# Gated MLP with per-batch low-rank adapters, residual, and output projection

A Trainium2 kernel in raw Bass, and a series of changes to it. Each change is traced through the code, then its result is given.

The kernel runs two halves of four batches, 1024 tokens each, and in each half walks ten blocks of 256 hidden features and a last block of 192. SP loads weights, tokens and adapters into four `raw` slots (the down A matrices into `Ad_raw`); Vector transposes each weight, token or adapter item there into a `turned` slot, Scalar writes its high part to its home, and GpSimd (Vector for the even x items) writes the remainder as the low part. PE builds each product from high and low parts in four PSUM tensors, Scalar and Vector form the gated activations, and Vector adds the down products into `acc`. The sum then returns to `X`, PE applies `w_out` and its adapter, Vector transposes the result into `stage`, and Scalar stores it. Semaphores whose targets are computed from the half, the block and the item number order the engines.

## The inputs

The reference program's inputs, by name, type and shape:

~~~text
x: float32 [8, 256, 1024]
itok_B_2_6: int32 [8]
itok_B_1_7: int32 [8]
L0_cond_W_gate: float32 [2752, 1024]
L0_cond_W_up: float32 [2752, 1024]
L0_cond_W_down: float32 [1024, 2752]
L0_cond_A_gate: float32 [1, 16, 16, 1024]
L0_cond_B_gate: float32 [1, 16, 2752, 16]
L0_cond_A_up: float32 [1, 16, 16, 1024]
L0_cond_B_up: float32 [1, 16, 2752, 16]
L0_cond_A_down: float32 [1, 16, 16, 2752]
L0_cond_B_down: float32 [1, 16, 1024, 16]
L1_cond_weight: float32 [1024, 1024]
L1_cond_bias: float32 [1024]
L1_cond_lora_a_weights: float32 [8, 16, 1024]
L1_cond_lora_b_weights: float32 [8, 1024, 16]
L1_cond_scaling_factors: float32 [8]
~~~

## The kernel

This version passes the check below. Parts that the changes do not touch are left out, as marked.

~~~python
from contextlib import ExitStack
import concourse.bass as bass
from concourse import mybir
F32 = mybir.dt.float32
F32R = mybir.dt.float32r
ACT = mybir.ActivationFunctionType
ALU = mybir.AluOpType
P = 128
Q = 32
NQ = P // Q
RAW = 4
TURNED = 2
START = 2
BEFORE, AFTER = "before", "after"
class Tally:
    def __init__(self, before, body, after, turns):
        self.before, self.body, self.turns = before, body, turns
        self.total = before + turns * body + after
    def at(self, h, s, n):
        if s is BEFORE:
            return h * self.total + n
        if s is AFTER:
            return h * self.total + (self.before + self.turns * self.body + n)
        return h * self.total + s * self.body + (self.before + n)
def build(nc, x, l0_index, l1_index, w_gate, w_up, w_down, a_gate, b_gate, a_up, b_up, a_down, b_down,
          w_out, bias_in, a_out, b_out, scale_in, out):
    NB, NS, H = x.shape
    F = w_gate.shape[0]
    R = a_gate.shape[2]
    HALVES = 2
    BH = NB // HALVES
    T = BH * NS
    TT = 512
    NT = T // TT
    KT = H // P
    HQ = H // NQ
    FB = 256
    TURNS = F // FB - 1
    HC = P // 2
    ADDS = KT + 1
    assert (NS, TT, 2 * R, F % FB, F // FB) == (256, 2 * NS, Q, P + HC, 10)
    assert l0_index.shape[0] == NB and NT == 2 and KT == 8
    tokens = x.rearrange("b s h -> (b s) h")
    out_tokens = out.rearrange("b s h -> (b s) h")
    with ExitStack() as ctx:
        def sbuf(name, shape, dtype=F32):
            return ctx.enter_context(nc.sbuf_tensor(name, shape, dtype))
        def sem(name):
            return ctx.enter_context(nc.semaphore(name))
        X = sbuf("X", [P, 2, KT, T], F32R)
        acc = sbuf("acc", [P, ADDS, T])
        act = sbuf("act", [P, 2, 2, T], F32R)
        Wd = sbuf("Wd", [P, 2, 2, KT, P], F32R)
        Wk = [sbuf(f"Wk{j}", [P, 2, KT, P], F32R) for j in range(2)]
        raw = [sbuf(f"raw{j}", [P, 1024]) for j in range(RAW)]
        turned = [sbuf(f"turned{j}", [P, 1024]) for j in range(TURNED)]
        work = [sbuf(f"work{j}", [P, T]) for j in range(2)]
        Bf = sbuf("Bf", [96, 2, 2, 2, P], F32R)
        Ad_raw = sbuf("Ad_raw", [2 * Q, FB])
        Ad_turned = sbuf("Ad_turned", [P, 2, 2, Q])
        Ad = sbuf("Ad", [P, 2, 2, 2, Q], F32R)
        Tm = [sbuf(f"Tm{j}", [96, T], F32R) for j in range(2)]
        stage = [sbuf(f"stage{j}", [P, 16, 64]) for j in range(2)]
        zeros = sbuf("zeros", [96, 2, HC])
        bias = sbuf("bias", [P, KT])
        scale_row = sbuf("scale_row", [Q, BH])
        pick = sbuf("pick", [Q, BH])
        pick_half = sbuf("pick_half", [Q, BH])
        pick_scale = sbuf("pick_scale", [Q, BH])
        ps = [ctx.enter_context(nc.psum_tensor(f"ps{j}", [P, T], F32)) for j in range(4)]
        raw_full = [sem(f"raw_full{j}") for j in range(RAW)]
        turned_full = [sem(f"turned_full{j}") for j in range(TURNED)]
        hi_full = [sem(f"hi_full{j}") for j in range(TURNED)]
        lo_full = [sem(f"lo_full{j}") for j in range(TURNED)]
        wk_used = [[sem(f"wk_used{j}{g}") for g in range(2)] for j in range(2)]
        ad_loaded, ad_turned, ad_hi, ad_full = (sem(n) for n in ("ad_loaded", "ad_turned", "ad_hi", "ad_full"))
        unit_done = [[sem(f"unit_done{w}{c}") for c in range(2)] for w in range(2)]
        silu_done = [sem(f"silu_done{c}") for c in range(2)]
        mult_done = [sem(f"mult_done{c}") for c in range(2)]
        act_hi = [sem(f"act_hi{c}") for c in range(2)]
        act_full = [sem(f"act_full{c}") for c in range(2)]
        t_copied, t_summed, t_masked, t_hi, t_full = (sem(n) for n in (
            "t_copied", "t_summed", "t_masked", "t_hi", "t_full"))
        down_done, down_added = sem("down_done"), sem("down_added")
        a_products = sem("a_products")
        down_t = sem("down_t")
        acc_set, x1_hi = sem("acc_set"), sem("x1_hi")
        x1_full = [sem(f"x1_full{j}") for j in range(2)]
        out_done, out_added, out_turned = (sem(n) for n in ("out_done", "out_added", "out_turned"))
        out_stored = [sem(f"out_stored{m}") for m in range(2)]
        bias_loaded, pick_set, pick_ready, zeros_set = (sem(n) for n in (
            "bias_loaded", "pick_set", "pick_ready", "zeros_set"))
        BLOCKS = TURNS + 2
        ITEMS_BEFORE, TURN_ITEMS, ITEMS_AFTER = 16, 8, 24
        FIRST_ITEMS = ["G", "x0", "x1", "U", "Agu0", "x2", "x3", "Agu1", "x4", "x5", "x6", "Bg", "x7", "Bu"]
        X_AT = [FIRST_ITEMS.index(f"x{i}") for i in range(8)]
        AGU = [FIRST_ITEMS.index(f"Agu{p}") for p in range(NT)]
        AL = 12
        DMAS = 4
        CHUNKS = [2 * BLOCKS, 2 * BLOCKS - 1]
        WK_USED = [CHUNKS[0] + KT // 2, CHUNKS[1] + 1 + KT // 2]
        DOWNS = BLOCKS * ADDS
        A_PRODUCTS = NT + 1
        T_PARTS = 4 * NT
        GATE_T, UP_T, DOWN_T, OUT_T = ([2 * p + w + 1 for p in range(NT)] if w < 2 else
                                       [2 * w + p + 1 for p in range(NT)] for w in range(4))
        def in_ring(ring, h, s, n):
            return n % ring, Tally(ITEMS_BEFORE // ring, TURN_ITEMS // ring, ITEMS_AFTER // ring, TURNS).at(
                h, s, n // ring)
        def turned_at(h, s, n):
            return in_ring(TURNED, h, s, n)
        def by_vector(n, item):
            return item[0] == "x" and int(item[1]) % 2 == 0
        def item_full(eng, h, s, n, granules=2):
            j, before = turned_at(h, s, n)
            eng.wait_ge(lo_full[j], START + before * 2 + granules)
        def down_pair(b, i):
            if isinstance(b, int) and b == BLOCKS - 1:
                return (3 + i) % 4
            return 3 - i % 2
        def out_pair(k):
            return (k + 1) % 4
        block = ctx.enter_context(nc.Block())
        @block.sync
        def _(sp):
            with sp.Fori(0, HALVES) as h:
                def indices(table, rows):
                    flat = table.rearrange("(o n) -> o n", o=1)
                    return [sp.value_load(flat[:, bass.ds(h * BH + b, 1)], min_val=0, max_val=rows - 1)
                            for b in range(BH)]
                def slot(s, n):
                    last = n - RAW
                    if s is BEFORE and last < 0:
                        for j in range(TURNED):
                            sp.wait_ge(turned_full[j], START + turned_at(h, BEFORE, 0)[1])
                    else:
                        j, before = turned_at(h, s, last)
                        sp.wait_ge(turned_full[j], START + before + 1)
                    return raw[n % RAW], raw_full[n % RAW]
                def load_rows(s, n, w, group, step, nq):
                    buf, full = slot(s, n)
                    rows = w.rearrange("(g i) m -> i g m", i=Q)
                    for c in range(NQ):
                        sp.dma_start(buf[c * Q:(c + 1) * Q, 0:nq * HQ].rearrange("i (q m) -> i q m", q=nq),
                                     rows[:, bass.ds(group, nq, step), c * HQ:(c + 1) * HQ]).then_inc(full, 16)
                def load_down(s, n, e, b):
                    buf, full = slot(s, n)
                    rows = w_down.rearrange("(g i) f -> i g f", i=Q)
                    for q in range(NQ):
                        sp.dma_start(buf[q * Q:(q + 1) * Q, :].rearrange("i (g f) -> i g f", f=2 * Q),
                                     rows[:, 16 * e:16 * e + 16, bass.ds(b * FB + q * 2 * Q, 2 * Q)]
                                     ).then_inc(full, 16)
                def load_last_down(n, c):
                    buf, full = slot(AFTER, n)
                    rows = w_down.rearrange("(g i) f -> i g f", i=Q)
                    for q in range(NQ):
                        first = (BLOCKS - 1) * FB + c * P + (q % 2 if c else q) * Q
                        sp.dma_start(buf[q * Q:(q + 1) * Q, :].rearrange("i (g f) -> i g f", f=Q),
                                     rows[:, :, first:first + Q]).then_inc(full, 16)
                def load_b(s, n, b_all, f0, each):
                    buf, full = slot(s, n)
                    for b in range(BH):
                        src = b_all[0, bass.ds(l0[b], 1), bass.ds(f0, Q * each), :]
                        sp.dma_start(buf[0:Q, b * 128:b * 128 + each * R],
                                     src.rearrange("o (i j) r -> (o i) (j r)", i=Q)).then_inc(full, 16)
                def load_b_pair(s, n, b_all, index, p):
                    buf, full = slot(s, n)
                    for b in range(2):
                        src = b_all[bass.ds(index[2 * p + b], 1), :, :].rearrange("o (i j) r -> (o i) (j r)", i=Q)
                        for m in range(2):
                            sp.dma_start(buf[0:Q, b * 512 + m * 256:b * 512 + (m + 1) * 256],
                                         src[:, m * 256:(m + 1) * 256]).then_inc(full, 16)
                def load_a(s, n, parts):
                    buf, full = slot(s, n)
                    for g, (a_all, index) in enumerate(parts):
                        sp.dma_start(buf[g * R:(g + 1) * R, :],
                                     a_all[bass.ds(index, 1), :, :].rearrange("o r m -> (o r) m")
                                     ).then_inc(full, 16)
                def load_ad(b, features):
                    for i in range(BH):
                        src = a_down[0, bass.ds(l0[i], 1), :, bass.ds(b * FB, features)]
                        sp.dma_start(Ad_raw[i * R:(i + 1) * R, 0:features],
                                     src.rearrange("o r m -> (o r) m")).then_inc(ad_loaded, 16)
                def load_turn(s, b, last=False):
                    load_down(s, 0, 0, b)
                    load_down(s, 1, 1, b)
                    sp.wait_ge(ad_turned, START + h * BLOCKS + b)
                    load_ad(b, FB)
                    first = (b + 1) * (FB // Q)
                    second, step, nq, each = (first + 4, 1, 2, 6) if last else (first + 1, 2, NQ, 8)
                    load_rows(s, 2, w_gate, first, step, NQ)
                    load_b(s, 3, b_gate, (b + 1) * FB, each)
                    load_rows(s, 4, w_up, first, step, NQ)
                    load_b(s, 5, b_up, (b + 1) * FB, each)
                    load_rows(s, 6, w_gate, second, step, nq)
                    load_rows(s, 7, w_up, second, step, nq)
                def load_x(n):
                    first_col, first_token = n // 4 * 128, n % 4 * 256
                    buf, full = slot(BEFORE, X_AT[n])
                    for c in range(NQ):
                        col = c * HQ + first_col
                        src = tokens[bass.ds(h * T + first_token, 256), col:col + 128]
                        sp.dma_start(buf[c * Q:(c + 1) * Q, :].rearrange("i (t m) -> i t m", t=8),
                                     src.rearrange("(t i) m -> i t m", i=Q)).then_inc(full, 16)
                def load_agu(p):
                    load_a(BEFORE, AGU[p], [(a, l0[2 * p + b]) for a in (a_gate[0], a_up[0]) for b in range(2)])
                load_rows(BEFORE, 0, w_gate, 0, 2, NQ)
                load_x(0)
                load_x(1)
                load_rows(BEFORE, 3, w_up, 0, 2, NQ)
                l0 = indices(l0_index, a_gate.shape[1])
                load_agu(0)
                load_x(2)
                load_x(3)
                load_agu(1)
                load_x(4)
                load_x(5)
                load_x(6)
                load_b(BEFORE, 11, b_gate, 0, 8)
                load_x(7)
                load_b(BEFORE, 13, b_up, 0, 8)
                load_rows(BEFORE, 14, w_gate, 1, 2, NQ)
                load_rows(BEFORE, 15, w_up, 1, 2, NQ)
                with sp.Fori(0, TURNS) as s:
                    load_turn(s, s)
                load_turn(AFTER, TURNS, last=True)
                l1 = indices(l1_index, a_out.shape[0])
                load_last_down(8, 0)
                load_last_down(9, 1)
                load_b_pair(AFTER, 10, b_down[0], l0, 0)
                load_b_pair(AFTER, 11, b_down[0], l0, 1)
                load_a(AFTER, AL, [(a_out, l1[b]) for b in range(BH)])
                sp.wait_ge(ad_turned, START + h * BLOCKS + (BLOCKS - 1))
                buf, full = slot(AFTER, 13)
                load_ad(BLOCKS - 1, P + HC)
                for b in range(BH):
                    factor = scale_in.rearrange("(n o) -> n o", o=1)[bass.ds(l1[b], 1), :]
                    sp.dma_start(buf[0:Q, b:b + 1], factor.to_broadcast([Q, 1]),
                                 allow_slow_non_contiguous=True).then_inc(full, 16)
                for k in range(KT):
                    if k == 2:
                        load_b_pair(AFTER, 16, b_out, l1, 0)
                        load_b_pair(AFTER, 17, b_out, l1, 1)
                    load_rows(AFTER, 14 + k + (2 if k >= 2 else 0), w_out, k, KT, NQ)
        def places(item, g, j, last=False, k_out=0):
            src, ks = turned[j], slice(4 * g, 4 * g + 4)
# ... lines 247 to 288 left out
        def _(act_eng):
# ... lines 290 to 293 left out
            with eng.Fori(0, HALVES) as h:
# ... lines 295 to 319 left out
                def hi(s, n, item, at=0, last_b=False):
                    j, before = turned_at(h, s, n)
                    eng.wait_ge(turned_full[j], START + before + 1)
                    for g in range(2):
                        home_free(item, g, at)
                        src, homes, _ = places(item, g, j, last_b, at)
                        if last_b and g:
                            w = "gu".index(item[1])
                            nc.scalar.activation(Bf[:, w, g, :, (1 - w) * HC:(2 - w) * HC], zeros[:, :, :], ACT.Copy)
                        for home in homes:
                            last = nc.scalar.activation(home, src, ACT.Copy)
                        last.then_inc(hi_full[j], 1)
                def silu(c, b, m=P):
                    eng.wait_ge(unit_done[0][c], START + h * BLOCKS + b + 1)
                    if m < P:
                        eng.wait_ge(unit_done[1][c], START + h * BLOCKS + b + 1)
                    eng.wait_ge(act_full[c], START + h * BLOCKS + b)
                    eng.wait_ge(t_full, h * T_PARTS + 2 * NT)
                    nc.scalar.activation(work[c][0:m, :], ps[2 * c][0:m, :], ACT.Silu).then_inc(silu_done[c], 1)
                def act_high(c, b, m=P):
                    eng.wait_ge(mult_done[c], START + h * BLOCKS + b + 1)
                    eng.wait_ge(down_done, START + h * DOWNS + b * ADDS)
                    nc.scalar.activation(act[0:m, c, 0, :], work[c][0:m, :], ACT.Copy).then_inc(act_hi[c], 1)
                def ad_high(b):
                    eng.wait_ge(ad_turned, START + h * BLOCKS + b + 1)
                    eng.wait_ge(down_done, START + h * DOWNS + b * ADDS)
                    nc.scalar.activation(Ad[:, :, :, 0, :], Ad_turned[:, :, :, :], ACT.Copy).then_inc(ad_hi, 1)
                def t_copy(src, w, p):
                    ts = slice(p * TT, (p + 1) * TT)
                    nc.scalar.activation(work[w][0:Q, ts], src[:, ts], ACT.Copy).then_inc(t_copied, 1)
                def t_high(w, p, part):
                    ts = slice(p * TT, (p + 1) * TT)
                    eng.wait_ge(t_masked, h * T_PARTS + part)
                    nc.scalar.activation(Tm[w][0:Q, ts], work[w][0:Q, ts], ACT.Copy)
                    nc.scalar.activation(Tm[w][2 * Q:3 * Q, ts], work[w][0:Q, ts], ACT.Copy).then_inc(t_hi, 1)
                def turn(s, b, last=False):
                    act_high(0, b)
                    hi(s, 0, "D0", b)
                    hi(s, 1, "D1", b)
                    ad_high(b)
                    hi(s, 2, "G", 2 * b + 2)
                    silu(1, b)
                    hi(s, 3, "Bg", b + 1, last)
                    hi(s, 4, "U", 2 * b + 2)
                    act_high(1, b)
                    hi(s, 5, "Bu", b + 1, last)
                    silu(0, b + 1)
                    hi(s, 6, "Gh" if last else "G", 2 * b + 3)
                    hi(s, 7, "Uh" if last else "U", 2 * b + 3)
                for n, item in enumerate(FIRST_ITEMS):
                    hi(BEFORE, n, item)
                for p in range(NT):
                    eng.wait_ge(a_products, h * A_PRODUCTS + (p + 1))
                    t_copy(ps[2][Q:2 * Q, :], 0, p)
                    t_copy(ps[2][3 * Q:4 * Q, :], 1, p)
                for p in range(NT):
                    t_high(0, p, GATE_T[p])
                    t_high(1, p, UP_T[p])
                silu(0, 0)
                hi(BEFORE, 14, "G", 1)
                hi(BEFORE, 15, "U", 1)
                with eng.Fori(0, TURNS) as s:
                    turn(s, s)
                turn(AFTER, TURNS, last=True)
# ... lines 384 to 392 left out
                eng.wait_ge(down_t, h + 1)
                t_copy(acc[Q:2 * Q, KT, :], 1, 0)
                eng.wait_ge(down_added, START + h * DOWNS + ((BLOCKS - 1) * ADDS + 1))
                t_copy(acc[Q:2 * Q, KT, :], 1, 1)
                for p in range(NT):
                    t_high(1, p, DOWN_T[p])
                for k in range(KT):
# ... lines 400 to 403 left out
                    eng.wait_ge(down_added, START + h * DOWNS + (BLOCKS - 1) * ADDS + 2 + k)
                    nc.scalar.activation(X[:, 0, k, :], acc[:, k, :], ACT.Copy).then_inc(x1_hi, 1)
                hi(AFTER, 14, "O", 0)
                eng.wait_ge(a_products, h * A_PRODUCTS + NT + 1)
# ... lines 408 to 415 left out
                def store(pair):
                    for m in range(2):
                        eng.wait_ge(out_turned, START + h * KT + (2 * pair + m + 1))
                        for q in range(NQ):
                            col = q * HQ + pair * 2 * Q
                            rows = out_tokens[bass.ds(h * T + m * TT, TT), col:col + 2 * Q]
                            eng.dma_start(rows.rearrange("(t i) m -> i t m", i=Q),
                                          stage[m][q * Q:(q + 1) * Q, :, :]).then_inc(out_stored[m], 16)
                for k in range(KT):
                    if k + 2 < KT:
# ... lines 426 to 428 left out
            for m in range(2):
                eng.wait_ge(out_stored[m], START + HALVES * (KT // 2) * NQ * 16)
        @block.gpsimd
        def _(eng):
            for sem_ in (*lo_full, ad_full):
                eng.sem_inc(sem_, START)
            for q in range(NQ):
                eng.dma_start(bias[q * Q:(q + 1) * Q, :],
                              bias_in.rearrange("(q k i) -> q i k", q=NQ, k=KT)[q],
                              allow_slow_non_contiguous=True).then_inc(bias_loaded, 16)
            eng.memset(zeros[:, :, :], 0.0).then_inc(zeros_set, 1)
            eng.memset(pick[:, :], 1.0).then_inc(pick_set, 1)
            eng.wait_ge(pick_set, 1)
            parity = pick[:, :].rearrange("p (w b) -> p w b", b=2)
            eng.affine_select(out=parity[:, :, 0], in_=parity[:, :, 0], compare_op=ALU.is_ge, fill=0.0,
                              base=R - 1, pattern=[[0, 2]], channel_multiplier=-1).then_inc(pick_set, 1)
            eng.affine_select(out=parity[:, :, 1], in_=parity[:, :, 1], compare_op=ALU.is_ge, fill=0.0,
                              base=-R, pattern=[[0, 2]], channel_multiplier=1).then_inc(pick_set, 1)
            eng.wait_ge(pick_set, 3)
            nc.gpsimd.tensor_scalar(pick_half[:, :], pick[:, :], 0.5, None, ALU.mult).then_inc(pick_ready, 1)
            with eng.Fori(0, HALVES) as h:
                def lo(s, n, item, at=0, last_b=False):
                    j, before = turned_at(h, s, n)
                    across = item[0] == "B"
                    if across:
                        item_full(eng, h, s, n - 1)
                        if item == "Bd0":
                            eng.wait_ge(ad_full, START + h * BLOCKS + BLOCKS)
                    for g in range(2):
                        eng.wait_ge(hi_full[j], before * 2 + (g + 1))
                        src, homes, home = places(item, g, j, last_b, at)
                        if item == "scale":
                            nc.gpsimd.tensor_tensor(home, homes[0], pick[:, 2 * g:2 * g + 2],
                                                    ALU.mult).then_inc(lo_full[j], 1)
                        else:
                            nc.gpsimd.tensor_tensor(home, src, homes[0].bitcast(F32),
                                                    ALU.subtract).then_inc(lo_full[j], 1)
                        if across:
                            item_full(eng, h, s, n, granules=g + 1)
                def ad_low(b):
                    eng.wait_ge(ad_hi, h * BLOCKS + b + 1)
                    nc.gpsimd.tensor_tensor(Ad[:, :, :, 1, :], Ad_turned[:, :, :, :],
                                            Ad[:, :, :, 0, :].bitcast(F32), ALU.subtract).then_inc(ad_full, 1)
                def x1_low(k):
                    eng.wait_ge(x1_hi, h * KT + k + 1)
                    nc.gpsimd.tensor_tensor(X[:, 1, k, :], acc[:, k, :], X[:, 0, k, :].bitcast(F32),
                                            ALU.subtract).then_inc(x1_full[0], 1)
                def acc_start(ks):
                    for k in ks:
                        nc.gpsimd.tensor_tensor(acc[:, k, :], X[:, 0, k, :].bitcast(F32),
                                                X[:, 1, k, :].bitcast(F32), ALU.add).then_inc(acc_set, 1)
                def turn(s, b, last=False):
                    lo(s, 0, "D0")
                    lo(s, 1, "D1")
                    ad_low(b)
                    for n, item in enumerate(("G", "Bg", "U", "Bu", "Gh" if last else "G", "Uh" if last else "U")):
                        lo(s, 2 + n, item, last_b=last)
# ... lines 486 to 516 left out
        def _(eng):
            for sem_ in (*turned_full, ad_turned, *act_full, *mult_done, down_added, out_turned, out_added):
                eng.sem_inc(sem_, START)
            with eng.Fori(0, HALVES) as h:
                def turn_item(s, n, item, nq=NQ):
                    j, before = turned_at(h, s, n)
                    jr, loaded = in_ring(RAW, h, s, n)
                    eng.wait_ge(raw_full[jr], (loaded + 1) * (DMAS * 16))
                    eng.wait_ge(lo_full[j], START + before * 2)
                    src, dst = raw[jr], turned[j]
                    if item in ("G", "U", "Gh", "Uh", "O"):
                        last = nc.vector.transpose(
                            dst[:, 0:KT * nq * Q].rearrange("p (k q i) -> p k q i", k=KT, q=nq),
                            src[:, 0:nq * HQ].rearrange("p (q k i) -> p k q i", q=nq, k=KT))
                    elif item in ("Agu0", "Agu1", "Al"):
                        for w in range(2):
                            for q in range(NQ):
                                last = nc.vector.transpose(
                                    dst[q * Q:(q + 1) * Q, 0:512].rearrange(
                                        "p (k w i) -> p k w i", k=KT, w=2)[:, :, w, :],
                                    src[w * Q:(w + 1) * Q, q * HQ:(q + 1) * HQ].rearrange(
                                        "p (k i) -> p k i", k=KT))
                    elif item[0] == "x":
                        last = nc.vector.transpose(dst[:, :].rearrange("p (k t i) -> p k t i", k=4, t=8),
                                                   src[:, :].rearrange("p (t k i) -> p k t i", t=8, k=4))
                    elif item in ("Dc0", "Dc1"):
                        last = nc.vector.transpose(dst[:, :], src[:, :])
                    elif item in ("D0", "D1"):
                        last = nc.vector.transpose(
                            dst[:, :].rearrange("p (c g i) -> p c g i", c=2, g=16),
                            src[:, :].rearrange("p (g c i) -> p c g i", g=16, c=2))
                    elif item in ("Bg", "Bu"):
                        each = 2 * nq
                        for w in range(NT):
                            last = nc.vector.transpose(
                                dst[0:Q, w * FB:w * FB + Q * each].rearrange("p (i j) -> p j i", j=each),
                                src[0:Q, w * FB:(w + 1) * FB].rearrange("p (b j r) -> p j b r", b=2, r=R)[
                                    :, 0:each, :, :])
                    elif item == "scale":
                        last = nc.vector.tensor_copy(dst[0:Q, 0:BH], src[0:Q, 0:BH])
                    else:
                        last = nc.vector.transpose(
                            dst[0:Q, :].rearrange("p (i j) -> p j i", j=Q),
                            src[0:Q, :].rearrange("p (b j r) -> p j b r", b=2, r=R))
                    last.then_inc(turned_full[j], 1)
                def item_low(n, item):
                    j, before = turned_at(h, BEFORE, n)
                    for g in range(2):
                        eng.wait_ge(hi_full[j], before * 2 + (g + 1))
                        src, homes, home = places(item, g, j)
                        nc.vector.tensor_tensor(home, src, homes[0].bitcast(F32), ALU.subtract
                                                ).then_inc(lo_full[j], 1)
                def turn_ad(b, last=False):
                    eng.wait_ge(ad_loaded, (h * BLOCKS + b + 1) * BH * 16)
                    eng.wait_ge(ad_full, START + h * BLOCKS + b)
                    for w in range(NT):
# ... lines 573 to 578 left out
                def multiply(c, b, up, m=P):
                    eng.wait_ge(unit_done[1][c], START + h * BLOCKS + b + 1)
                    eng.wait_ge(silu_done[c], START + h * BLOCKS + b + 1)
                    nc.vector.tensor_tensor(work[c][0:m, :], work[c][0:m, :], up, ALU.mult
                                            ).then_inc(mult_done[c], 1)
                def act_low(c, b):
                    eng.wait_ge(act_hi[c], h * BLOCKS + b + 1)
                    nc.vector.tensor_tensor(act[:, c, 1, :], work[c][:, :], act[:, c, 0, :].bitcast(F32),
                                            ALU.subtract).then_inc(act_full[c], 1)
                def t_sum(src, w, p, part, factors):
                    one = work[w][0:Q, p * TT:(p + 1) * TT]
                    eng.wait_ge(t_copied, h * T_PARTS + part)
                    nc.vector.tensor_tensor(one, one, src[:, p * TT:(p + 1) * TT], ALU.add).then_inc(t_summed, 1)
                    eng.wait_ge(t_summed, h * T_PARTS + part)
                    one = one.rearrange("p (b t) -> p b t", b=2)
                    nc.vector.tensor_tensor(one, one, factors[:, 2 * p:2 * p + 2].unsqueeze(2).to_broadcast([Q, 2, NS]),
                                            ALU.mult).then_inc(t_masked, 1)
                def t_low(w, p, part):
                    ts = slice(p * TT, (p + 1) * TT)
                    eng.wait_ge(t_hi, h * T_PARTS + part)
                    nc.vector.tensor_tensor(Tm[w][Q:2 * Q, ts], work[w][0:Q, ts], Tm[w][0:Q, ts].bitcast(F32),
                                            ALU.subtract).then_inc(t_full, 1)
                def x1_low(k):
                    eng.wait_ge(x1_hi, h * KT + k + 1)
                    nc.vector.tensor_tensor(X[:, 1, k, :], acc[:, k, :], X[:, 0, k, :].bitcast(F32),
                                            ALU.subtract).then_inc(x1_full[1], 1)
                def add_down(b, i):
                    base = h * DOWNS + b * ADDS
                    pair = down_pair(b, i)
                    eng.wait_ge(down_done, START + base + i + 1)
                    dst = acc[0:2 * Q, KT, :] if i == 0 else acc[:, i - 1, :]
                    src = ps[pair][0:2 * Q, :] if i == 0 else ps[pair][:, :]
                    nc.vector.tensor_tensor(dst, dst, src, ALU.add).then_inc(down_added, 1)
                def turn(s, b, last=False):
# ... lines 613 to 616 left out
                    turn_item(s, 2, "G")
                    turn_item(s, 3, "Bg", 3 if last else NQ)
                    turn_item(s, 4, "U")
                    multiply(1, b, ps[3][:, :])
                    act_low(1, b)
                    turn_item(s, 5, "Bu", 3 if last else NQ)
                    turn_item(s, 6, "Gh" if last else "G", 2 if last else NQ)
                    turn_item(s, 7, "Uh" if last else "U", 2 if last else NQ)
                    multiply(0, b + 1, ps[1][:, :])
                    eng.wait_ge(down_added, START + h * DOWNS + b * ADDS)
                    eng.wait_ge(acc_set, h * (KT + 1) + (KT + 1))
                    for i in range(ADDS):
                        add_down(b, i)
                for n, item in enumerate(FIRST_ITEMS):
                    turn_item(BEFORE, n, item)
                    if n and by_vector(n - 1, FIRST_ITEMS[n - 1]):
                        item_low(n - 1, FIRST_ITEMS[n - 1])
                eng.wait_ge(pick_ready, 1)
                for p in range(NT):
                    t_sum(ps[2][0:Q, :], 0, p, GATE_T[p], pick_half)
                    t_sum(ps[2][2 * Q:3 * Q, :], 1, p, UP_T[p], pick_half)
                for p in range(NT):
                    t_low(0, p, GATE_T[p])
                    t_low(1, p, UP_T[p])
                turn_item(BEFORE, 14, "G")
                turn_item(BEFORE, 15, "U")
                nc.vector.memset(acc[0:2 * Q, KT, :], 0.0).then_inc(acc_set, 1)
                multiply(0, 0, ps[1][:, :])
                with eng.Fori(0, TURNS) as s:
                    turn(s, s)
                turn(AFTER, TURNS, last=True)
                b = BLOCKS - 1
                act_low(0, b)
                turn_item(AFTER, 8, "Dc0")
                turn_item(AFTER, 9, "Dc1")
                turn_ad(b, last=True)
                turn_item(AFTER, 10, "Bd0")
                turn_item(AFTER, 11, "Bd1")
                multiply(1, b, ps[2][HC:P, :], HC)
                eng.wait_ge(act_hi[1], h * BLOCKS + b + 1)
                nc.vector.tensor_tensor(act[HC:P, 1, 0, :], work[1][0:HC, :], act[0:HC, 1, 0, :].bitcast(F32),
                                        ALU.subtract).then_inc(act_full[1], 1)
                eng.wait_ge(down_added, START + h * DOWNS + b * ADDS)
                eng.wait_ge(down_done, START + h * DOWNS + b * ADDS + 1)
                for p in range(NT):
                    part = acc[0:2 * Q, KT, p * TT:(p + 1) * TT]
                    nc.vector.tensor_tensor(part, part, ps[down_pair(b, 0)][0:2 * Q, p * TT:(p + 1) * TT],
                                            ALU.add).then_inc((down_t, down_added)[p], 1)
                for p in range(NT):
                    t_sum(acc[0:Q, KT, :], 1, p, DOWN_T[p], pick_half)
                for p in range(NT):
                    t_low(1, p, DOWN_T[p])
# ... lines 669 to 683 left out
                turn_item(AFTER, 19, "O")
                eng.wait_ge(bias_loaded, NQ * 16)
                for k in range(KT):
                    if k + 4 < KT:
                        turn_item(AFTER, 20 + k, "O")
                    for p in range(NT):
# ... lines 690 to 694 left out
                        if k % 2:
                            eng.wait_ge(out_added, START + out_count)
                            eng.wait_ge(out_stored[p], START + h * (KT // 2 * NQ * 16) + k // 2 * (NQ * 16))
                            nc.vector.transpose(
                                stage[p][:, :, :].rearrange("p t (k i) -> p t k i", k=2),
# ... lines 700 to 702 left out
        def _(eng):
            for sem_ in (*wk_used[0], *wk_used[1], *unit_done[0], *unit_done[1], down_done, out_done):
                eng.sem_inc(sem_, START)
            with eng.Fori(0, HALVES) as h:
                def matmul(dst, stationary, moving, start=False, stop=False):
                    return nc.tensor.matmul(dst, stationary, moving, start=start, stop=stop)
                def tok(p):
                    return slice(p * TT, (p + 1) * TT)
                def three(dst, w_hi, w_lo, moving, start=False, stop=False, pairs=range(NT)):
                    for p in pairs:
                        matmul(dst[:, tok(p)], w_hi, moving[0][:, tok(p)], start=start)
# ... lines 714 to 717 left out
                    return last
                def tiles(dst, j, ks, pairs=range(NT), stop=False):
                    for k in ks:
                        last = three(dst, Wk[j][:, 0, k, :], Wk[j][:, 1, k, :], [X[:, 0, k, :], X[:, 1, k, :]],
                                     start=(k == 0), stop=(stop and k == KT - 1), pairs=pairs)
                    return last
                def over_width(dst, j, items):
                    for g in range(2):
                        for item in items:
                            item_full(eng, h, *item, granules=g + 1)
                        tiles(dst, j, range(4 * g, 4 * g + 4)).then_inc(wk_used[j][g], 1)
                def adapter(dst, stationary, moving, p, stop=True):
                    return matmul(dst[:, tok(p)], stationary, moving[:, tok(p)], stop=stop)
                def adapters(dst, w, c, parts, stop=True):
                    for p in range(NT):
                        eng.wait_ge(t_full, h * T_PARTS + parts[p])
                        last = adapter(dst, Bf[:, w, c, p, :], Tm[w], p, stop)
                    last.then_inc(unit_done[w][c], 1)
# ... lines 736 to 753 left out
                def down_tile(dst, k, c, stop=False):
                    return three(dst, Wd[:, c, 0, k, :], Wd[:, c, 1, k, :], [act[:, c, 0, :], act[:, c, 1, :]],
                                 start=(c == 0), stop=stop)
                def down_tile_half(dst, k):
                    for p in range(NT):
                        matmul(dst[:, tok(p)], Wd[:, 1, 0, k, :], act[:, 1, 0, tok(p)])
                    for p in range(NT):
                        matmul(dst[:, tok(p)], Wd[0:HC, 1, 1, k, :], act[0:HC, 1, 0, tok(p)])
                def turn(s, b, last=False):
# ... lines 763 to 766 left out
                    eng.wait_ge(ad_full, START + h * BLOCKS + b + 1)
                    item_full(eng, h, s, 0)
                    item_full(eng, h, s, 1)
                    for i in range(ADDS):
                        dst = ps[down_pair(b, i)]
                        if i < 2:
                            eng.wait_ge((mult_done, silu_done)[i][1], START + h * BLOCKS + b + 1)
                        else:
                            eng.wait_ge(down_added, START + h * DOWNS + b * ADDS + (i - 1))
                        for c in range(2):
                            done = (a_down(dst, c, False, c == 1) if i == 0 else
                                    down_tile(dst, i - 1, c, stop=(c == 1)))
                        done.then_inc(down_done, 1)
                def a_gate_up(p, kq):
                    item_full(eng, h, BEFORE, AGU[p], granules=kq + 1)
                    for k in range(4 * kq, 4 * kq + 4):
                        for l in range(2):
                            last = matmul(ps[2][:, tok(p)], Wd[:, 1, p, k, :], X[:, l, k, tok(p)],
                                          start=(k == 0 and l == 0), stop=(k == KT - 1 and l == 1))
                    return last
                def x_loaded(p, kq):
                    for n in X_AT[4 * kq + 2 * p:4 * kq + 2 * p + 2]:
                        item_full(eng, h, BEFORE, n)
                def first_unit(w, p, kq):
                    item_full(eng, h, BEFORE, (0, 3)[w], granules=kq + 1)
                    return tiles(ps[w], w, range(4 * kq, 4 * kq + 4), pairs=[p])
                eng.wait_ge(out_added, START + h * KT * NT)
                for p in range(NT):
                    x_loaded(p, 0)
                    for w in range(2):
                        last = first_unit(w, p, 0)
                        if p == NT - 1:
                            last.then_inc(wk_used[w][0], 1)
                    a_gate_up(p, 0)
                for p in range(NT):
                    x_loaded(p, 1)
                    a_gate_up(p, 1).then_inc(a_products, 1)
                    last = first_unit(0, p, 1)
                last.then_inc(wk_used[0][1], 1)
                for p in range(NT):
                    last = first_unit(1, p, 1)
                last.then_inc(wk_used[1][1], 1)
                for w in range(2):
                    item_full(eng, h, BEFORE, (11, 13)[w])
                    adapters(ps[w], w, 0, (GATE_T, UP_T)[w])
                with eng.Fori(0, TURNS) as s:
                    turn(s, s)
                turn(AFTER, TURNS)
# ... lines 815 to 821 left out
                eng.wait_ge(ad_full, START + h * BLOCKS + BLOCKS)
                item_full(eng, h, AFTER, 8)
                item_full(eng, h, AFTER, 9)
                eng.wait_ge(down_added, START + base)
                a_down(ps[3], 0, False, False)
# ... lines 827 to 887 left out
_INS = ["x", "itok_B_2_6", "itok_B_1_7", "L0_cond_W_gate", "L0_cond_W_up", "L0_cond_W_down",
# ... lines 889 to 891 left out
_OUTS = [((8, 256, 1024), "float32")]
def kernel(**inputs):
# ... lines 894 to 899 left out
    for name in _INS:
        a = _np.ascontiguousarray(inputs[name])
        arrays[f"in_{name}_dram"] = a
        args.append(nc.dram_tensor(f"in_{name}_dram", a.shape, _mybir.dt.from_np(a.dtype), kind="ExternalInput").ap())
    for i, (shape, dtype) in enumerate(_OUTS):
        dt = _mybir.dt.from_np(_np.dtype(dtype))
        args.append(nc.dram_tensor(f"out_{i}_dram", shape, dt, kind="ExternalOutput").ap())
# ... lines 907 to 910 left out
~~~

## The check

Each version is built for the chip and then run in the instruction-level simulator with its race detector on. The run must end, and the outputs must be finite and agree with the reference within bounds. A version can fail by a data race (a PSUM bank conflict among them), a semaphore race, a deadlock, NaN or inf, wrong values, a read of memory that it has not written, or a refusal by the build. The simulator fills memory that was never written with NaN and refuses most reads of bytes that still belong to an earlier tile.

## Change 1, to the kernel above

~~~diff
--- before.py
+++ after.py
@@ -9,7 +9,7 @@
 Q = 32
 NQ = P // Q
 RAW = 4
-TURNED = 2
+TURNED = 4
 START = 2
 BEFORE, AFTER = "before", "after"
 class Tally:
@@ -60,7 +60,8 @@
         Ad_turned = sbuf("Ad_turned", [P, 2, 2, Q])
         Ad = sbuf("Ad", [P, 2, 2, 2, Q], F32R)
         Tm = [sbuf(f"Tm{j}", [96, T], F32R) for j in range(2)]
-        stage = [sbuf(f"stage{j}", [P, 16, 64]) for j in range(2)]
+        stage = [part.rearrange("p (t m) -> p t m", m=2 * Q) for part in (work[1][:, :], acc[:, KT, :])]
+        indices = sbuf("indices", [1, 2 * NB], mybir.dt.int32)
         zeros = sbuf("zeros", [96, 2, HC])
         bias = sbuf("bias", [P, KT])
         scale_row = sbuf("scale_row", [Q, BH])
@@ -88,6 +89,7 @@
         x1_full = [sem(f"x1_full{j}") for j in range(2)]
         out_done, out_added, out_turned = (sem(n) for n in ("out_done", "out_added", "out_turned"))
         out_stored = [sem(f"out_stored{m}") for m in range(2)]
+        indices_loaded = sem("indices_loaded")
         bias_loaded, pick_set, pick_ready, zeros_set = (sem(n) for n in (
             "bias_loaded", "pick_set", "pick_ready", "zeros_set"))
         BLOCKS = TURNS + 2
@@ -123,11 +125,13 @@
         block = ctx.enter_context(nc.Block())
         @block.sync
         def _(sp):
+            for n, table in enumerate((l0_index, l1_index)):
+                sp.dma_start(indices[:, n * NB:(n + 1) * NB], table.rearrange("(o n) -> o n", o=1)
+                             ).then_inc(indices_loaded, 16)
             with sp.Fori(0, HALVES) as h:
-                def indices(table, rows):
-                    flat = table.rearrange("(o n) -> o n", o=1)
-                    return [sp.value_load(flat[:, bass.ds(h * BH + b, 1)], min_val=0, max_val=rows - 1)
-                            for b in range(BH)]
+                def batch_indices(table, rows):
+                    return [sp.value_load(indices[:, bass.ds(h * BH + (table * NB + b), 1)], min_val=0,
+                                          max_val=rows - 1) for b in range(BH)]
                 def slot(s, n):
                     last = n - RAW
                     if s is BEFORE and last < 0:
@@ -208,7 +212,8 @@
                 load_x(0)
                 load_x(1)
                 load_rows(BEFORE, 3, w_up, 0, 2, NQ)
-                l0 = indices(l0_index, a_gate.shape[1])
+                sp.wait_ge(indices_loaded, 2 * 16)
+                l0 = batch_indices(0, a_gate.shape[1])
                 load_agu(0)
                 load_x(2)
                 load_x(3)
@@ -224,7 +229,7 @@
                 with sp.Fori(0, TURNS) as s:
                     load_turn(s, s)
                 load_turn(AFTER, TURNS, last=True)
-                l1 = indices(l1_index, a_out.shape[0])
+                l1 = batch_indices(1, a_out.shape[0])
                 load_last_down(8, 0)
                 load_last_down(9, 1)
                 load_b_pair(AFTER, 10, b_down[0], l0, 0)
@@ -368,6 +373,7 @@
                     hi(s, 7, "Uh" if last else "U", 2 * b + 3)
                 for n, item in enumerate(FIRST_ITEMS):
                     hi(BEFORE, n, item)
+                eng.wait_ge(out_stored[0], START + h * (KT // 2 * NQ * 16))
                 for p in range(NT):
                     eng.wait_ge(a_products, h * A_PRODUCTS + (p + 1))
                     t_copy(ps[2][Q:2 * Q, :], 0, p)
@@ -640,6 +646,7 @@
                     t_low(1, p, UP_T[p])
                 turn_item(BEFORE, 14, "G")
                 turn_item(BEFORE, 15, "U")
+                eng.wait_ge(out_stored[1], START + h * (KT // 2 * NQ * 16))
                 nc.vector.memset(acc[0:2 * Q, KT, :], 0.0).then_inc(acc_set, 1)
                 multiply(0, 0, ps[1][:, :])
                 with eng.Fori(0, TURNS) as s:
@@ -780,26 +787,29 @@
                 def a_gate_up(p, kq):
                     item_full(eng, h, BEFORE, AGU[p], granules=kq + 1)
                     for k in range(4 * kq, 4 * kq + 4):
+                        x_loaded(p, k)
                         for l in range(2):
                             last = matmul(ps[2][:, tok(p)], Wd[:, 1, p, k, :], X[:, l, k, tok(p)],
                                           start=(k == 0 and l == 0), stop=(k == KT - 1 and l == 1))
                     return last
-                def x_loaded(p, kq):
-                    for n in X_AT[4 * kq + 2 * p:4 * kq + 2 * p + 2]:
-                        item_full(eng, h, BEFORE, n)
+                def x_loaded(p, k):
+                    if k % 2 == 0:
+                        for n in X_AT[k // 4 * 4 + 2 * p:k // 4 * 4 + 2 * p + 2]:
+                            item_full(eng, h, BEFORE, n, granules=k % 4 // 2 + 1)
                 def first_unit(w, p, kq):
                     item_full(eng, h, BEFORE, (0, 3)[w], granules=kq + 1)
-                    return tiles(ps[w], w, range(4 * kq, 4 * kq + 4), pairs=[p])
+                    for k in range(4 * kq, 4 * kq + 4):
+                        x_loaded(p, k)
+                        last = tiles(ps[w], w, [k], pairs=[p])
+                    return last
                 eng.wait_ge(out_added, START + h * KT * NT)
                 for p in range(NT):
-                    x_loaded(p, 0)
                     for w in range(2):
                         last = first_unit(w, p, 0)
                         if p == NT - 1:
                             last.then_inc(wk_used[w][0], 1)
                     a_gate_up(p, 0)
                 for p in range(NT):
-                    x_loaded(p, 1)
                     a_gate_up(p, 1).then_inc(a_products, 1)
                     last = first_unit(0, p, 1)
                 last.then_inc(wk_used[0][1], 1)
~~~

The change gives `turned` four slots, makes `stage` two views of `work[1]` and `acc[:, KT, :]` with `out_stored` waits, reads the batch indices from SBUF, and splits the waits in `x_loaded`. Two things are to be checked: whether the stores from both `stage` views finish before the next half overwrites them, and whether each "B" item in `lo` starts after the preceding GpSimd items complete.

`store` issues `NQ` = 4 DMAs per `m` for each of `KT // 2` = 4 pairs, so a half adds 4 × 4 × 16 = 256 to each `out_stored`. In half 1 Scalar waits for `START` + 256 before `t_copy` writes `work[1]`, and Vector before the memset of `acc[0:2 * Q, KT, :]`. Both views are stored by then.

`Bg` is item 11, guarded by `item_full(eng, h, s, n - 1)`. Item 10 is `x6`, which `by_vector` gives to Vector; GpSimd's own earlier item is 9, `x5`. With two slots both 9 and 11 used slot 1, so `turn_item` held item 11 until `x5` was counted. With four, item 11 uses slot 3, whose count covers items 3 and 7.

The Trainium skill's "GPSIMD Engine Reference" states that a Q7 core starts its next instruction once its own share is done. `Tm` stacks high, low and high bands, so the low part of `Bf`, which an item marked `across` moves off rows 0 to 31, belongs in the third band, partitions 64 to 95. Cores 0 and 1, reading rows 0 to 31 of `turned`, therefore write `Bg`'s low part there while cores 4 and 5 may still be writing `x5` into `X` on the same partitions, which the `across` waits are meant to prevent.

Verdict: it fails with a data race.

Result: the version failed with a data race.

~~~text
RaceCondition: Serialization hazard (Pool instruction with Q7 core 4 writing SBUF partitions 64-79 then Pool instruction with Q7 core 0 writing SBUF partitions 64-79): the earlier instruction is Pool instruction #28 and engine Pool is only synchronized with Pool instructions through #26 when the current instruction issues; two Q7 cores both reading, or both writing, the same 16 SBUF partitions at the same time can corrupt data and hang the Pool engine (seen on trn2 hardware). Make the Pool engine wait for the earlier instruction's completion before it issues the current one.
Earlier instruction:
[cut]
~~~

## Change 2, to the kernel above

~~~diff
--- before.py
+++ after.py
@@ -784,22 +784,24 @@
                             last = matmul(ps[2][:, tok(p)], Wd[:, 1, p, k, :], X[:, l, k, tok(p)],
                                           start=(k == 0 and l == 0), stop=(k == KT - 1 and l == 1))
                     return last
-                def x_loaded(p, kq):
-                    for n in X_AT[4 * kq + 2 * p:4 * kq + 2 * p + 2]:
-                        item_full(eng, h, BEFORE, n)
+                def x_loaded(p, k):
+                    if k % 2 == 0:
+                        for n in X_AT[k // 4 * 4 + 2 * p:k // 4 * 4 + 2 * p + 2]:
+                            item_full(eng, h, BEFORE, n, granules=k % 4 // 2 + 1)
                 def first_unit(w, p, kq):
                     item_full(eng, h, BEFORE, (0, 3)[w], granules=kq + 1)
-                    return tiles(ps[w], w, range(4 * kq, 4 * kq + 4), pairs=[p])
+                    for k in range(4 * kq, 4 * kq + 4):
+                        x_loaded(p, k)
+                        last = tiles(ps[w], w, [k], pairs=[p])
+                    return last
                 eng.wait_ge(out_added, START + h * KT * NT)
                 for p in range(NT):
-                    x_loaded(p, 0)
                     for w in range(2):
                         last = first_unit(w, p, 0)
                         if p == NT - 1:
                             last.then_inc(wk_used[w][0], 1)
                     a_gate_up(p, 0)
                 for p in range(NT):
-                    x_loaded(p, 1)
                     a_gate_up(p, 1).then_inc(a_products, 1)
                     last = first_unit(0, p, 1)
                 last.then_inc(wk_used[0][1], 1)
~~~

The change makes `x_loaded` wait for the x items by granule and moves its calls from the two loops over `p` into `first_unit`. Two things are to be checked: whether every `X` chunk that `a_gate_up` reads is complete before its matmuls, and whether the count `k % 4 // 2 + 1` covers both chunks `k` and `k + 1`.

In the second loop over `p`, PE runs `a_gate_up(p, 1)` ahead of `first_unit(0, p, 1)`. For `p` = 0 its matmuls read chunks 4 to 7 of `X` at tokens that `x4` and `x5`, items 8 and 9, bring in. The wait inside `a_gate_up` is for `AGU[0]`, item 4: slot 0, `before` = 2, hence `lo_full[0]` at `START` + 6. The highest count PE has asked of that slot by then is `START` + 8, for `x3`, item 6. The first granule of `x4` is counted at `START` + 9.

The `x_loaded` call that asks for `START` + 9 stands in `first_unit(0, 0, 1)`, behind these matmuls. Scalar's `hi` may still be writing chunk 4 when PE reads it. Chunks 0 to 3 are covered, because `first_unit(w, p, 0)` runs before `a_gate_up(p, 0)`.

An x item holds four chunks, two per granule. `k % 4 // 2 + 1` gives 1 at `k` 0 and 4 and 2 at `k` 2 and 6, so the count covers `k` and `k + 1`. It is right, and for `a_gate_up(0, 1)` it is asked too late.

Verdict: it fails with a data race.

Result: the version failed with a data race.

~~~text
RaceCondition: Single-core race (core 0)
READ(X) without proper synchronization with prior op WRITE(X) which is Activation instruction #17, but this READ is only synchronized with Activation instructions through #15.
Prior Instruction I-961 : ACT Activation wait:S[wk_used11]>=R[Activation_tmp_906] out=[dt.float32r@X_set+4096:[[16384, 128], [1024, 2], [1, 256]]] in=[dt.float32@turned0_set:[[1024, 128], [1, 512]], 0, 1, 0] func=ActivationFunctionType.Copy  update:S[hi_full0]++1
Current Instruction I-3185 :  PE Matmult wait:S[lo_full0]>=R[PE_tmp_3146] out=[dt.float32@ps2_set:[[1024, 128], [1, 512]]] in=[dt.float32r@X_set+4096:[[16384, 128], [1, 512]], dt.float32r@Wd_set+2560:[[4096, 128], [1, 128]]] start_tensor_calc=False stop_tensor_calc=False tile_size=(128, 128) tile_position=(0, 0) 
~~~

## Change 3, to the kernel above

~~~diff
--- before.py
+++ after.py
@@ -60,7 +60,8 @@
         Ad_turned = sbuf("Ad_turned", [P, 2, 2, Q])
         Ad = sbuf("Ad", [P, 2, 2, 2, Q], F32R)
         Tm = [sbuf(f"Tm{j}", [96, T], F32R) for j in range(2)]
-        stage = [sbuf(f"stage{j}", [P, 16, 64]) for j in range(2)]
+        stage = [part.rearrange("p (t m) -> p t m", m=2 * Q) for part in (work[1][:, :], acc[:, KT, :])]
+        indices = sbuf("indices", [1, 2 * NB], mybir.dt.int32)
         zeros = sbuf("zeros", [96, 2, HC])
         bias = sbuf("bias", [P, KT])
         scale_row = sbuf("scale_row", [Q, BH])
@@ -368,6 +369,7 @@
                     hi(s, 7, "Uh" if last else "U", 2 * b + 3)
                 for n, item in enumerate(FIRST_ITEMS):
                     hi(BEFORE, n, item)
+                eng.wait_ge(out_stored[0], START + h * (KT // 2 * NQ * 16))
                 for p in range(NT):
                     eng.wait_ge(a_products, h * A_PRODUCTS + (p + 1))
                     t_copy(ps[2][Q:2 * Q, :], 0, p)
~~~

The change makes `stage` two views of `work[1]` and `acc[:, KT, :]`, allocates an `indices` tensor, and adds an `out_stored[0]` wait before the first `t_copy` calls of a half. Two things are to be checked: whether the stores from `stage[0]` finish before `t_copy` writes `work[1]`, and whether the stores from `stage[1]` finish before the memset of `acc[:, KT, :]`.

Scalar's added wait asks `out_stored[0]` for `START` in half 0 and `START` + 256 in half 1. `store` issues four DMAs of 16 for each of four pairs, 256 in a half, so at that count every store from `stage[0]` has landed. `t_copy` stands behind the wait, and Vector's `t_sum` touches `work[1]` only after `t_copied`. This view is safe.

`stage[1]` is `acc[:, KT, :]`, counted by `out_stored[1]`. Vector's wait at `k` = 7 in half 0 asks for `START` + 3 × 64 and then lets the last pair be transposed; that pair's four stores bring the count to `START` + 256 only afterwards. In half 1 Vector passes `t_sum`, `t_low` and `turn_item(BEFORE, 15, "U")` and reaches `nc.vector.memset(acc[0:2 * Q, KT, :], 0.0)`.

`t_copied` does lie behind Scalar's wait, but that wait is on `out_stored[0]`. The last pair's `m` = 1 stores are issued after its `m` = 0 stores and finish independently of them. The memset writes rows 0 to 63 while the stores with `q` 0 and 1 may still be reading those rows.

Verdict: it fails with a data race.

Result: the version failed with a data race.

~~~text
RaceCondition: Single-core race (core 0)
WRITE(acc) without proper synchronization with prior op READ(acc) that updates out_stored1 to 210, but this WRITE only waited on out_stored1 >= 194. The prior op is SDMA packets on HWDGE queue of Activation (qActDynamicHW) engines 0,1,2,3,4,5,6,7,8,9,10,11,12,13,14,15 (#28 on engine 0).
Prior Instruction I-1652 : ACT DMACopy out=[dt.float32@out_0_dram_set:R[Activation_tmp_1650][[1024, 32], [32768, 16], [1, 64]], R64[Activation_bcreg1_lo:Activation_bcreg1_hi]] in=[dt.float32@acc_set+8192:[[9216, 32], [64, 16], [1, 64]], R64[Activation_bcreg1_lo:Activation_bcreg1_hi]] queue=qActDynamicHW mode=Copy oob_is_err=True cce_op=AluOpType.bypass single_packet=False ant_dge_precooked=True  update:S[out_stored1]+=16
[cut]
~~~

## Change 4, to the kernel above

~~~diff
--- before.py
+++ after.py
@@ -88,6 +88,7 @@
         x1_full = [sem(f"x1_full{j}") for j in range(2)]
         out_done, out_added, out_turned = (sem(n) for n in ("out_done", "out_added", "out_turned"))
         out_stored = [sem(f"out_stored{m}") for m in range(2)]
+        indices_loaded = sem("indices_loaded")
         bias_loaded, pick_set, pick_ready, zeros_set = (sem(n) for n in (
             "bias_loaded", "pick_set", "pick_ready", "zeros_set"))
         BLOCKS = TURNS + 2
@@ -368,6 +369,7 @@
                     hi(s, 7, "Uh" if last else "U", 2 * b + 3)
                 for n, item in enumerate(FIRST_ITEMS):
                     hi(BEFORE, n, item)
+                eng.wait_ge(out_stored[0], START + h * (KT // 2 * NQ * 16))
                 for p in range(NT):
                     eng.wait_ge(a_products, h * A_PRODUCTS + (p + 1))
                     t_copy(ps[2][Q:2 * Q, :], 0, p)
@@ -640,6 +642,7 @@
                     t_low(1, p, UP_T[p])
                 turn_item(BEFORE, 14, "G")
                 turn_item(BEFORE, 15, "U")
+                eng.wait_ge(out_stored[1], START + h * (KT // 2 * NQ * 16))
                 nc.vector.memset(acc[0:2 * Q, KT, :], 0.0).then_inc(acc_set, 1)
                 multiply(0, 0, ps[1][:, :])
                 with eng.Fori(0, TURNS) as s:
@@ -780,26 +783,29 @@
                 def a_gate_up(p, kq):
                     item_full(eng, h, BEFORE, AGU[p], granules=kq + 1)
                     for k in range(4 * kq, 4 * kq + 4):
+                        x_loaded(p, k)
                         for l in range(2):
                             last = matmul(ps[2][:, tok(p)], Wd[:, 1, p, k, :], X[:, l, k, tok(p)],
                                           start=(k == 0 and l == 0), stop=(k == KT - 1 and l == 1))
                     return last
-                def x_loaded(p, kq):
-                    for n in X_AT[4 * kq + 2 * p:4 * kq + 2 * p + 2]:
-                        item_full(eng, h, BEFORE, n)
+                def x_loaded(p, k):
+                    if k % 2 == 0:
+                        for n in X_AT[k // 4 * 4 + 2 * p:k // 4 * 4 + 2 * p + 2]:
+                            item_full(eng, h, BEFORE, n, granules=k % 4 // 2 + 1)
                 def first_unit(w, p, kq):
                     item_full(eng, h, BEFORE, (0, 3)[w], granules=kq + 1)
-                    return tiles(ps[w], w, range(4 * kq, 4 * kq + 4), pairs=[p])
+                    for k in range(4 * kq, 4 * kq + 4):
+                        x_loaded(p, k)
+                        last = tiles(ps[w], w, [k], pairs=[p])
+                    return last
                 eng.wait_ge(out_added, START + h * KT * NT)
                 for p in range(NT):
-                    x_loaded(p, 0)
                     for w in range(2):
                         last = first_unit(w, p, 0)
                         if p == NT - 1:
                             last.then_inc(wk_used[w][0], 1)
                     a_gate_up(p, 0)
                 for p in range(NT):
-                    x_loaded(p, 1)
                     a_gate_up(p, 1).then_inc(a_products, 1)
                     last = first_unit(0, p, 1)
                 last.then_inc(wk_used[0][1], 1)
~~~

The change adds waits on `out_stored[0]` and `out_stored[1]` early in each half, allocates a semaphore `indices_loaded`, and makes `x_loaded` wait by granule inside `a_gate_up` and `first_unit`. Two things are to be checked: whether the `out_stored` counts awaited are reached in both halves, and whether the granules awaited cover every `X` chunk that the matmuls read.

`START + h * (KT // 2 * NQ * 16)` is `START` in half 0 and `START` + 256 in half 1. Vector already asks for `START` at `k` = 1 of half 0, ahead of the first transposes that `store` depends on, so that count is present from the outset. Scalar's closing wait asks for `START` + 2 × 256 after two equal trips, 256 per trip. Half 0's stores are issued by Scalar in its own earlier trip and need only Vector's earlier transposes, so neither wait closes a circle.

For even `k`, `x_loaded` takes two x items of 256 tokens, the 512 of `tok(p)`: items 1 and 2, then 8 and 9 for `p` = 0; items 5 and 6, then 10 and 12 for `p` = 1. Each item holds four chunks, two per granule, and `k % 4 // 2 + 1` is 1 at `k` 0 and 4 and 2 at `k` 2 and 6, which covers `k` and `k + 1`.

`lo_full` is raised by the low write, which itself waits for `hi_full`, so both values of `l` are in `X`. `a_gate_up` and `first_unit` each make the call ahead of the matmuls of that `k`.

Verdict: it passes the check.

Result: the version passed the check.

## Change 5, on top of change 4

~~~diff
--- before.py
+++ after.py
@@ -9,7 +9,7 @@
 Q = 32
 NQ = P // Q
 RAW = 4
-TURNED = 2
+TURNED = 4
 START = 2
 BEFORE, AFTER = "before", "after"
 class Tally:
@@ -60,7 +60,8 @@
         Ad_turned = sbuf("Ad_turned", [P, 2, 2, Q])
         Ad = sbuf("Ad", [P, 2, 2, 2, Q], F32R)
         Tm = [sbuf(f"Tm{j}", [96, T], F32R) for j in range(2)]
-        stage = [sbuf(f"stage{j}", [P, 16, 64]) for j in range(2)]
+        stage = [part.rearrange("p (t m) -> p t m", m=2 * Q) for part in (work[1][:, :], acc[:, KT, :])]
+        indices = sbuf("indices", [1, 2 * NB], mybir.dt.int32)
         zeros = sbuf("zeros", [96, 2, HC])
         bias = sbuf("bias", [P, KT])
         scale_row = sbuf("scale_row", [Q, BH])
@@ -124,11 +125,13 @@
         block = ctx.enter_context(nc.Block())
         @block.sync
         def _(sp):
+            for n, table in enumerate((l0_index, l1_index)):
+                sp.dma_start(indices[:, n * NB:(n + 1) * NB], table.rearrange("(o n) -> o n", o=1)
+                             ).then_inc(indices_loaded, 16)
             with sp.Fori(0, HALVES) as h:
-                def indices(table, rows):
-                    flat = table.rearrange("(o n) -> o n", o=1)
-                    return [sp.value_load(flat[:, bass.ds(h * BH + b, 1)], min_val=0, max_val=rows - 1)
-                            for b in range(BH)]
+                def batch_indices(table, rows):
+                    return [sp.value_load(indices[:, bass.ds(h * BH + (table * NB + b), 1)], min_val=0,
+                                          max_val=rows - 1) for b in range(BH)]
                 def slot(s, n):
                     last = n - RAW
                     if s is BEFORE and last < 0:
@@ -209,7 +212,8 @@
                 load_x(0)
                 load_x(1)
                 load_rows(BEFORE, 3, w_up, 0, 2, NQ)
-                l0 = indices(l0_index, a_gate.shape[1])
+                sp.wait_ge(indices_loaded, 2 * 16)
+                l0 = batch_indices(0, a_gate.shape[1])
                 load_agu(0)
                 load_x(2)
                 load_x(3)
@@ -225,7 +229,7 @@
                 with sp.Fori(0, TURNS) as s:
                     load_turn(s, s)
                 load_turn(AFTER, TURNS, last=True)
-                l1 = indices(l1_index, a_out.shape[0])
+                l1 = batch_indices(1, a_out.shape[0])
                 load_last_down(8, 0)
                 load_last_down(9, 1)
                 load_b_pair(AFTER, 10, b_down[0], l0, 0)
@@ -453,7 +457,8 @@
                     j, before = turned_at(h, s, n)
                     across = item[0] == "B"
                     if across:
-                        item_full(eng, h, s, n - 1)
+                        for earlier in (n - 2, n - 1):
+                            item_full(eng, h, s, earlier)
                         if item == "Bd0":
                             eng.wait_ge(ad_full, START + h * BLOCKS + BLOCKS)
                     for g in range(2):
~~~

The change gives `turned` four slots, makes `stage` views of `work[1]` and `acc[:, KT, :]`, reads the batch indices from SBUF, and has "B" items in `lo` wait for two earlier items. Two things are to be checked: whether those waits cover the preceding GpSimd work in a four-slot ring, and whether stores from both `stage` views finish before those bytes are rewritten.

`Bg`, item 11, now waits for items 9 and 10. Item 10, `x6`, is Vector's by `by_vector`; item 9, `x5`, is GpSimd's, and `lo_full[1]` at `START` + 2 × 2 + 2 counts both of its granules in half 0. `Bu`, item 13, waits for 11 and 12, the latter GpSimd's `x7`. Inside `turn` GpSimd handles every item, so `n - 1` is its newest. For every "B" item, those after the turns included, the wait on `n - 2` restores the order that the two-slot ring gave through `turn_item`.

By the Trainium skill's "GPSIMD Engine Reference", an instruction completes when all eight cores are done, and a core takes its next share after the last. The newest completed item therefore covers the older work, the `ad_low` inside `turn` included. The item counts 16, 8 and 24 divide by four, so `in_ring` stays exact.

A half adds 4 × 4 × 16 = 256 to each `out_stored`. In half 1 Scalar waits for `START` + 256 on `out_stored[0]` before `t_copy` writes `work[1]`, and Vector for the same on `out_stored[1]` before the memset. The index reads are ordered too: two DMAs give the awaited 32, and the highest index is 4 + 8 + 3 = 15 of 16.

Verdict: it passes the check.

Result: the version passed the check.

## Change 6, on top of change 5

~~~diff
--- before.py
+++ after.py
@@ -647,7 +647,6 @@
                     t_low(1, p, UP_T[p])
                 turn_item(BEFORE, 14, "G")
                 turn_item(BEFORE, 15, "U")
-                eng.wait_ge(out_stored[1], START + h * (KT // 2 * NQ * 16))
                 nc.vector.memset(acc[0:2 * Q, KT, :], 0.0).then_inc(acc_set, 1)
                 multiply(0, 0, ps[1][:, :])
                 with eng.Fori(0, TURNS) as s:
~~~

The change removes the Vector engine's wait on `out_stored[1]` before the memset of `acc[0:2 * Q, KT, :]`. Two things are to be checked: whether the previous half's stores from `stage[1]` finish before that memset writes the same bytes, and whether the transposes into `stage[1]` follow the half's last reads of `acc[:, KT, :]` as the down adapter's sum.

`stage[1]` is a view of `acc[:, KT, :]`, and Scalar's `store` reads it with four DMAs for each of four pairs, adding 256 to `out_stored[1]` in a half. Vector's wait at `k` = 7 in half 0 asks for `START` + 3 × 64 = `START` + 192. The last pair is transposed after that wait, and its four stores supply the remaining 64 later.

In half 1 Vector runs `t_sum`, `t_low`, `turn_item(BEFORE, 14, "G")` and `turn_item(BEFORE, 15, "U")`, then the memset. `t_sum` waits for `t_copied`, which lies behind Scalar's wait on `out_stored[0]`; that semaphore counts the `m` = 0 stores, and the `m` = 1 stores complete separately. The memset zeroes rows 0 to 63, which the last stores with `q` 0 and 1 may still be reading.

The other direction is sound. `t_sum(acc[0:Q, KT, :], 1, p, DOWN_T[p], pick_half)` waits for `t_copied`, so Scalar's reads of rows 32 to 63 are finished, and after its own read it waits for `t_summed`, so Vector's own reads are finished before its transposes too. The old output can be lost only across the halves.

Verdict: it fails with a data race.

Result: the version failed with a data race.

~~~text
RaceCondition: Single-core race (core 0)
WRITE(acc) without proper synchronization with prior op READ(acc) that updates out_stored1 to 210, but this WRITE only waited on out_stored1 >= 194. The prior op is SDMA packets on HWDGE queue of Activation (qActDynamicHW) engines 0,1,2,3,4,5,6,7,8,9,10,11,12,13,14,15 (#28 on engine 0).
Prior Instruction I-1615 : ACT DMACopy out=[dt.float32@out_0_dram_set:R[Activation_tmp_1613][[1024, 32], [32768, 16], [1, 64]], R64[Activation_bcreg1_lo:Activation_bcreg1_hi]] in=[dt.float32@acc_set+8192:[[9216, 32], [64, 16], [1, 64]], R64[Activation_bcreg1_lo:Activation_bcreg1_hi]] queue=qActDynamicHW mode=Copy oob_is_err=True cce_op=AluOpType.bypass single_packet=False ant_dge_precooked=True  update:S[out_stored1]+=16
[cut]
~~~

## Change 7, on top of change 5

~~~diff
--- before.py
+++ after.py
@@ -373,7 +373,6 @@
                     hi(s, 7, "Uh" if last else "U", 2 * b + 3)
                 for n, item in enumerate(FIRST_ITEMS):
                     hi(BEFORE, n, item)
-                eng.wait_ge(out_stored[0], START + h * (KT // 2 * NQ * 16))
                 for p in range(NT):
                     eng.wait_ge(a_products, h * A_PRODUCTS + (p + 1))
                     t_copy(ps[2][Q:2 * Q, :], 0, p)
~~~

The change removes the Scalar engine's wait on `out_stored[0]` before the loop of `t_copy` calls that opens each half's adapter work. Two things are to be checked: whether the transposes into `stage[0]` follow the half's last reads of `work[1]`, and whether the previous half's stores from `stage[0]` finish before `t_copy` writes `work[1]` again.

`stage[0]` is a view of `work[1]`. For the down adapter, Scalar's `t_high(1, p, DOWN_T[p])` reads that buffer and raises `t_hi`; Vector's `t_low(1, p, DOWN_T[p])` waits for `t_hi` and reads it too. Vector comes to its loop over `k`, where the transposes write `stage[p]`, after both, and ahead of each transpose it waits for `out_added`, which its own additions raise behind both reads. These reads precede the transposes.

Across the halves, `store` adds 4 pairs × 4 DMAs × 16 = 256 to `out_stored[0]`. Vector's wait at `k` = 7 of half 0 asks for `START` + 3 × 64, so it leaves the last pair's four stores uncounted. Scalar issues them, and issuing a DMA does not complete it.

In half 1 Scalar runs the `hi` calls and waits for `a_products` at 3 + 1 = 4. That count comes from PE, whose half opened on `out_added` at `START` + 16, a count of Vector's additions; neither count includes a store. `t_copy(ps[2][3 * Q:4 * Q, :], 1, p)` then writes `work[1][0:Q, ts]`, the rows that the last store with `q` = 0 may still be reading.

Verdict: it fails with a data race.

Result: the version failed with a data race.

~~~text
RaceCondition: Single-core race (core 0)
WRITE(work1) without proper synchronization with prior op READ(work1) that updates out_stored0 to 210, but this WRITE only waited on out_stored0 >= 194. The prior op is SDMA packets on HWDGE queue of Activation (qActDynamicHW) engines 0,1,2,3,4,5,6,7,8,9,10,11,12,13,14,15 (#24 on engine 0).
Prior Instruction I-1587 : ACT DMACopy out=[dt.float32@out_0_dram_set:R[Activation_tmp_1585][[1024, 32], [32768, 16], [1, 64]], R64[Activation_bcreg1_lo:Activation_bcreg1_hi]] in=[dt.float32@work1_set:[[1024, 32], [64, 16], [1, 64]], R64[Activation_bcreg1_lo:Activation_bcreg1_hi]] queue=qActDynamicHW mode=Copy oob_is_err=True cce_op=AluOpType.bypass single_packet=False ant_dge_precooked=True  update:S[out_stored0]+=16
[cut]
~~~
